# Decoder block: the value projection moved behind the score maxima, with the waits around its PSUM bank reworked

A Trainium2 kernel in raw Bass, reviewed for correctness before it was run.

## The reference

~~~python
import numpy as np
import jax
import jax.numpy as jnp
def _softmax(x, axis=-1):
    return jax.nn.softmax(x, axis=axis)
def _gelu(x):
    return jax.nn.gelu(x, approximate=True)
def _silu(x):
    return jax.nn.silu(x)
def _sigmoid(x):
    return jax.nn.sigmoid(x)
def _layernorm(x, axis=-1, eps=1e-05):
    m = jnp.mean(x, axis=axis, keepdims=True)
    v = jnp.var(x, axis=axis, keepdims=True)
    return (x - m) / jnp.sqrt(v + eps)
def _scatter_add(tgt, idx, src, axis=0):
    return tgt.at[idx].add(src)
def _segment_sum(src, seg, n):
    return jax.ops.segment_sum(src, seg, n)
kernel_name = 'mk_decoder_postln_d1_seqx_r4_8337d4'
def setup_inputs(seed: int=0):
    np.random.seed(seed)
    _w = jnp.asarray
    def _rec_inputs():
        import jax
        import jax.numpy as jnp
        _rk = jax.random.key(seed)
        x = 7.22e-05 + 1 * jax.random.normal(jax.random.fold_in(_rk, 1), (16, 256, 256), jnp.float32)
        _lenS = 256 - jax.random.randint(jax.random.fold_in(_rk, 7), (16,), 0, max(1, 256 // 4) + 1, jnp.int32)
        _lenS2 = 256 - jax.random.randint(jax.random.fold_in(_rk, 8), (16,), 0, max(1, 256 // 4) + 1, jnp.int32)
        _ctx_1024P = jax.random.normal(jax.random.fold_in(_rk, 11), (16, 16, 256), jnp.float32)
        _ctx_1024c = jax.random.dirichlet(jax.random.fold_in(_rk, 511), 0.3 * jnp.ones((16,), jnp.float32), (16, 256))
        _ctx_1024t = jnp.einsum('bsk,bkd->bsd', _ctx_1024c, _ctx_1024P)
        _ctx_1024t = _ctx_1024t * jax.lax.rsqrt(jnp.mean(jnp.square(_ctx_1024t)) + 1e-12) * 0.953939
        ctx_1024 = 4.13588e-05 + 0.999923 * (_ctx_1024t + 0.3 * jax.random.normal(jax.random.fold_in(_rk, 611), (16, 256, 256), jnp.float32))
        return (x, ctx_1024)
    x, ctx_1024 = _rec_inputs()
    def _L0_attn_setup():
        import jax, jax.numpy as jnp
        import numpy as np
        EMB = 256
        HEADS = 16
        HEADSIZE = EMB // HEADS
        EPS = 1e-05
        def _layernorm(x, g, b):
            m = jnp.mean(x, axis=-1, keepdims=True)
            v = jnp.mean((x - m) ** 2, axis=-1, keepdims=True)
            return (x - m) * jax.lax.rsqrt(v + EPS) * g + b
        key = jax.random.key(seed)
        ks = jax.random.split(key, 6)
        B, T = (4, 512)
        s = 1.0 / np.sqrt(EMB)
        return {'x': jax.random.normal(ks[0], (B, T, EMB), dtype=jnp.float32), 'Wk': jax.random.normal(ks[1], (EMB, EMB), dtype=jnp.float32) * s, 'Wq': jax.random.normal(ks[2], (EMB, EMB), dtype=jnp.float32) * s, 'Wv': jax.random.normal(ks[3], (EMB, EMB), dtype=jnp.float32) * s, 'Wo': jax.random.normal(ks[4], (EMB, EMB), dtype=jnp.float32) * s, 'bo': jnp.zeros((EMB,), dtype=jnp.float32), 'kln_g': jnp.ones((HEADSIZE,), dtype=jnp.float32), 'kln_b': jnp.zeros((HEADSIZE,), dtype=jnp.float32), 'qln_g': jnp.ones((HEADSIZE,), dtype=jnp.float32), 'qln_b': jnp.zeros((HEADSIZE,), dtype=jnp.float32)}
    _L0_attn_all = _L0_attn_setup()
    _L0_attn_in = {k: v for k, v in _L0_attn_all.items() if k in ('Wk', 'Wq', 'Wv', 'Wo', 'bo', 'kln_g', 'kln_b', 'qln_g', 'qln_b')}
    del _L0_attn_all
    def _L0_xattn_setup():
        import jax, jax.numpy as jnp
        import numpy as np
        D_MODEL = 256
        NUM_HEADS = 16
        HEAD_DIM = D_MODEL // NUM_HEADS
        ROPE_BASE = 10000.0
        def _rope_cos_sin(seq_len, head_dim, dtype):
            inv_freq = 1.0 / ROPE_BASE ** (jnp.arange(0, head_dim, 2, dtype=jnp.float32) / head_dim)
            t = jnp.arange(seq_len, dtype=jnp.float32)
            freqs = jnp.einsum('i,j->ij', t, inv_freq)
            emb = jnp.concatenate([freqs, freqs], axis=-1)
            return (jnp.cos(emb).astype(dtype), jnp.sin(emb).astype(dtype))
        def _rotate_half(x):
            x1, x2 = jnp.split(x, 2, axis=-1)
            return jnp.concatenate([-x2, x1], axis=-1)
        key = jax.random.key(seed)
        ks = jax.random.split(key, 12)
        B, S, D = (4, 512, D_MODEL)
        scale = 1.0 / np.sqrt(D)
        inp = {'query': jax.random.normal(ks[0], (B, S, D), jnp.float32), 'key': jax.random.normal(ks[1], (B, S, D), jnp.float32), 'value': jax.random.normal(ks[2], (B, S, D), jnp.float32), 'Wq': jax.random.normal(ks[3], (D, D), jnp.float32) * scale, 'bq': jnp.zeros((D,), jnp.float32), 'Wk': jax.random.normal(ks[4], (D, D), jnp.float32) * scale, 'bk': jnp.zeros((D,), jnp.float32), 'Wv': jax.random.normal(ks[5], (D, D), jnp.float32) * scale, 'bv': jnp.zeros((D,), jnp.float32), 'Wo': jax.random.normal(ks[6], (D, D), jnp.float32) * scale, 'bo': jnp.zeros((D,), jnp.float32)}
        return inp
    _L0_xattn_all = _L0_xattn_setup()
    _L0_xattn_in = {k: v for k, v in _L0_xattn_all.items() if k in ('Wq', 'bq', 'Wk', 'bk', 'Wv', 'bv', 'Wo', 'bo')}
    del _L0_xattn_all
    def _L0_ffn_setup():
        import jax, jax.numpy as jnp
        import numpy as np
        S, B, H, F, E, K = (512, 2, 256, 512, 8, 2)
        def _moe_forward(hidden_states, router_w, w1, b1, w2, b2):
            s, b, h = hidden_states.shape
            T = s * b
            x = hidden_states.reshape(T, h)
            logits = jnp.einsum('th,eh->te', x, router_w)
            topk_logits, topk_idx = jax.lax.top_k(logits, K)
            probs = jax.nn.softmax(topk_logits, axis=-1)
            combine = jnp.zeros((T, E), dtype=x.dtype)
            combine = combine.at[jnp.arange(T)[:, None], topk_idx].add(probs.astype(x.dtype))
            hmid = jnp.einsum('th,efh->etf', x, w1) + b1[:, None, :]
            hmid = jax.nn.gelu(hmid, approximate=False)
            y = jnp.einsum('etf,ehf->eth', hmid, w2) + b2[:, None, :]
            out = jnp.einsum('eth,te->th', y, combine)
            return out.reshape(s, b, h)
        key = jax.random.key(seed)
        ks = jax.random.split(key, 6)
        std = 0.02
        return {'hidden_states': jax.random.normal(ks[0], (S, B, H), dtype=jnp.float32), 'router_w': jax.random.normal(ks[1], (E, H), dtype=jnp.float32) * std, 'w1': jax.random.normal(ks[2], (E, F, H), dtype=jnp.float32) * (1.0 / np.sqrt(H)), 'b1': jnp.zeros((E, F), dtype=jnp.float32), 'w2': jax.random.normal(ks[3], (E, H, F), dtype=jnp.float32) * (1.0 / np.sqrt(F)), 'b2': jnp.zeros((E, H), dtype=jnp.float32)}
    _L0_ffn_all = _L0_ffn_setup()
    _L0_ffn_in = {k: v for k, v in _L0_ffn_all.items() if k in ('router_w', 'w1', 'b1', 'w2', 'b2')}
    del _L0_ffn_all
    return {'x': x, 'ctx_1024': ctx_1024, 'L0_attn_Wk': _L0_attn_in['Wk'], 'L0_attn_Wq': _L0_attn_in['Wq'], 'L0_attn_Wv': _L0_attn_in['Wv'], 'L0_attn_Wo': _L0_attn_in['Wo'], 'L0_attn_bo': _L0_attn_in['bo'], 'L0_attn_kln_g': _L0_attn_in['kln_g'], 'L0_attn_kln_b': _L0_attn_in['kln_b'], 'L0_attn_qln_g': _L0_attn_in['qln_g'], 'L0_attn_qln_b': _L0_attn_in['qln_b'], 'L0_xattn_Wq': _L0_xattn_in['Wq'], 'L0_xattn_bq': _L0_xattn_in['bq'], 'L0_xattn_Wk': _L0_xattn_in['Wk'], 'L0_xattn_bk': _L0_xattn_in['bk'], 'L0_xattn_Wv': _L0_xattn_in['Wv'], 'L0_xattn_bv': _L0_xattn_in['bv'], 'L0_xattn_Wo': _L0_xattn_in['Wo'], 'L0_xattn_bo': _L0_xattn_in['bo'], 'L0_ffn_router_w': _L0_ffn_in['router_w'], 'L0_ffn_w1': _L0_ffn_in['w1'], 'L0_ffn_b1': _L0_ffn_in['b1'], 'L0_ffn_w2': _L0_ffn_in['w2'], 'L0_ffn_b2': _L0_ffn_in['b2']}
def reference(x, ctx_1024, L0_attn_Wk, L0_attn_Wq, L0_attn_Wv, L0_attn_Wo, L0_attn_bo, L0_attn_kln_g, L0_attn_kln_b, L0_attn_qln_g, L0_attn_qln_b, L0_xattn_Wq, L0_xattn_bq, L0_xattn_Wk, L0_xattn_bk, L0_xattn_Wv, L0_xattn_bv, L0_xattn_Wo, L0_xattn_bo, L0_ffn_router_w, L0_ffn_w1, L0_ffn_b1, L0_ffn_w2, L0_ffn_b2):
    import jax
    import jax.numpy as jnp
    def _L0_attn_ref(x, Wk, Wq, Wv, Wo, bo, kln_g, kln_b, qln_g, qln_b):
        import jax, jax.numpy as jnp
        import numpy as np
        EMB = 256
        HEADS = 16
        HEADSIZE = EMB // HEADS
        EPS = 1e-05
        def _layernorm(x, g, b):
            m = jnp.mean(x, axis=-1, keepdims=True)
            v = jnp.mean((x - m) ** 2, axis=-1, keepdims=True)
            return (x - m) * jax.lax.rsqrt(v + EPS) * g + b
        B, T, E = x.shape
        k = jnp.einsum('bte,fe->btf', x, Wk).reshape(B, T, HEADS, HEADSIZE)
        q = jnp.einsum('bte,fe->btf', x, Wq).reshape(B, T, HEADS, HEADSIZE)
        v = jnp.einsum('bte,fe->btf', x, Wv).reshape(B, T, HEADS, HEADSIZE)
        k = _layernorm(k, kln_g, kln_b)
        q = _layernorm(q, qln_g, qln_b)
        scale = E ** (-0.25)
        q = q * scale
        k = k * scale
        dot = jnp.einsum('bihd,bjhd->bhij', q, k)
        causal = jnp.triu(jnp.ones((T, T), dtype=bool), k=1)
        dot = jnp.where(causal, -jnp.inf, dot)
        att = jax.nn.softmax(dot, axis=-1)
        out = jnp.einsum('bhij,bjhd->bihd', att, v).reshape(B, T, E)
        return jnp.einsum('bte,fe->btf', out, Wo) + bo
    def _L0_xattn_ref(query, key, value, Wq, bq, Wk, bk, Wv, bv, Wo, bo):
        import jax, jax.numpy as jnp
        import numpy as np
        D_MODEL = 256
        NUM_HEADS = 16
        HEAD_DIM = D_MODEL // NUM_HEADS
        ROPE_BASE = 10000.0
        def _rope_cos_sin(seq_len, head_dim, dtype):
            inv_freq = 1.0 / ROPE_BASE ** (jnp.arange(0, head_dim, 2, dtype=jnp.float32) / head_dim)
            t = jnp.arange(seq_len, dtype=jnp.float32)
            freqs = jnp.einsum('i,j->ij', t, inv_freq)
            emb = jnp.concatenate([freqs, freqs], axis=-1)
            return (jnp.cos(emb).astype(dtype), jnp.sin(emb).astype(dtype))
        def _rotate_half(x):
            x1, x2 = jnp.split(x, 2, axis=-1)
            return jnp.concatenate([-x2, x1], axis=-1)
        B, T, D = query.shape
        H, hd = (NUM_HEADS, HEAD_DIM)
        Q = (query @ Wq + bq).reshape(B, T, H, hd).transpose(0, 2, 1, 3)
        K = (key @ Wk + bk).reshape(B, -1, H, hd).transpose(0, 2, 1, 3)
        V = (value @ Wv + bv).reshape(B, -1, H, hd).transpose(0, 2, 1, 3)
        cos, sin = _rope_cos_sin(T, hd, Q.dtype)
        Q = Q * cos + _rotate_half(Q) * sin
        K = K * cos + _rotate_half(K) * sin
        scores = jnp.einsum('bhtd,bhsd->bhts', Q, K) / jnp.sqrt(jnp.asarray(hd, Q.dtype))
        attn = jax.nn.softmax(scores, axis=-1)
        context = jnp.einsum('bhts,bhsd->bhtd', attn, V)
        context = context.transpose(0, 2, 1, 3).reshape(B, T, D)
        return context @ Wo + bo
    def _L0_ffn_ref(hidden_states, router_w, w1, b1, w2, b2):
        import jax, jax.numpy as jnp
        import numpy as np
        S, B, H, F, E, K = (512, 2, 256, 512, 8, 2)
        def _moe_forward(hidden_states, router_w, w1, b1, w2, b2):
            s, b, h = hidden_states.shape
            T = s * b
            x = hidden_states.reshape(T, h)
            logits = jnp.einsum('th,eh->te', x, router_w)
            topk_logits, topk_idx = jax.lax.top_k(logits, K)
            probs = jax.nn.softmax(topk_logits, axis=-1)
            combine = jnp.zeros((T, E), dtype=x.dtype)
            combine = combine.at[jnp.arange(T)[:, None], topk_idx].add(probs.astype(x.dtype))
            hmid = jnp.einsum('th,efh->etf', x, w1) + b1[:, None, :]
            hmid = jax.nn.gelu(hmid, approximate=False)
            y = jnp.einsum('etf,ehf->eth', hmid, w2) + b2[:, None, :]
            out = jnp.einsum('eth,te->th', y, combine)
            return out.reshape(s, b, h)
        return _moe_forward(hidden_states, router_w, w1, b1, w2, b2)
    x = _layernorm(x + _L0_attn_ref(x, L0_attn_Wk, L0_attn_Wq, L0_attn_Wv, L0_attn_Wo, L0_attn_bo, L0_attn_kln_g, L0_attn_kln_b, L0_attn_qln_g, L0_attn_qln_b), axis=-1)
    x = _layernorm(x + _L0_xattn_ref(x, ctx_1024, ctx_1024, L0_xattn_Wq, L0_xattn_bq, L0_xattn_Wk, L0_xattn_bk, L0_xattn_Wv, L0_xattn_bv, L0_xattn_Wo, L0_xattn_bo), axis=-1)
    x = _layernorm(x + _L0_ffn_ref(x, L0_ffn_router_w, L0_ffn_w1, L0_ffn_b1, L0_ffn_w2, L0_ffn_b2), axis=-1)
    return x
_drawn_inputs = setup_inputs
def setup_inputs(seed=0):
    import zlib
    import numpy as np
    out = dict(_drawn_inputs(seed))
    spreads = {'L0_attn_bo': (0.0, 0.1),
     'L0_attn_kln_g': (1.0, 0.2),
     'L0_attn_kln_b': (0.0, 0.8),
     'L0_attn_qln_g': (1.0, 0.2),
     'L0_attn_qln_b': (0.0, 0.316),
     'L0_xattn_bq': (0.0, 0.1),
     'L0_xattn_bk': (0.0, 0.1),
     'L0_xattn_bv': (0.0, 0.1),
     'L0_xattn_bo': (0.0, 0.1),
     'L0_ffn_b1': (0.0, 0.1),
     'L0_ffn_b2': (0.0, 0.1)}
    factors = {}
    for name, (base, spread) in spreads.items():
        noise = np.random.default_rng([zlib.crc32(name.encode()), seed]).standard_normal(out[name].shape)
        drawn = base * np.exp(spread * noise) if base else spread * noise
        out[name] = jnp.asarray(drawn.astype(out[name].dtype))
    for name, factor in factors.items():
        out[name] = (out[name] * factor).astype(out[name].dtype)
    return out
~~~

## The kernel before

This version passed the check below.

Parts that the change does not touch are left out, as marked.

~~~python
from contextlib import ExitStack
import numpy as np
import concourse.bass as bass
from concourse import mybir
F32 = mybir.dt.float32
BF16 = mybir.dt.bfloat16
I32 = mybir.dt.int32
U32 = mybir.dt.uint32
ALU = mybir.AluOpType
ACT = mybir.ActivationFunctionType
AX = mybir.AxisListType
P = 128
B, T, E, H = 16, 256, 256, 16
D = E // H
NT = T // P
KC = E // P
N = B * T
NE, F, TOPK = 8, 512, 2
FC = F // P
EPS = 1e-5
GRP = 4
NG = H // GRP
NU = NG * NT
SLOTS = ((0, 0), (0, 1), (1, 0), (1, 1), (0, 2), (2, 0))
ROWS = len(SLOTS) * D
MASKED = -1e30
MAGIC = 0x5F3759DF - 2 ** 31
REGION = N + P
PADS = NE * REGION
ROW = 272
COL_CW, COL_ID = E, E + NE
TILES = (TOPK * N + NE * (P - 1)) // P + 1
TILES += TILES % 2
N_CST = 18
N_READY = 12
LNB = 4
# ... lines 37 to 68 left out
def decoder_block(nc, x, xT, ctxT, wqk_self, wv_self, wo_self, wq_x, wk_x, wv_x, wo_x, bo_self, bo_x,
                  gains, shifts, bq_x, bk_x, bv_x, rope, router, w1, b1, w2, b2, consts, tables, out):
    x1_dram = nc.dram_tensor("x1_dram", (N, E), F32, kind="Internal").ap()
    acc_dram = nc.dram_tensor("acc_dram", (N + P, E), F32, kind="Internal").ap()
    xs_dram = nc.dram_tensor("xs_dram", (PADS + P, ROW), F32, kind="Internal").ap()
    part_dram = nc.dram_tensor("part_dram", (2, 3, 2, E, T), BF16, kind="Internal").ap()
    with ExitStack() as ctx:
        def sb(name, shape, dt=F32):
            return ctx.enter_context(nc.sbuf_tensor(name, shape, dt))
        def sem(name):
            return ctx.enter_context(nc.semaphore(name))
# ... lines 80 to 165 left out
        PS = ctx.enter_context(nc.psum_tensor("PS", [P, 4096], F32))
        S = [PS[:, 0:1024], PS[:, 1024:2048]]
        O = PS[:, 2048:3072]
# ... lines 169 to 245 left out
        TURN_AT = 5
# ... lines 247 to 283 left out
        def _(sp):
            def load(b, cross, p):
                if v_pe.begun(b - 2):
                    sp.wait_ge(v_pe.sem, v_pe.after(b - 2))
                if qk_pe.begun(b - 2):
                    sp.wait_ge(qk_pe.sem, qk_pe.after(b - 2))
# ... lines 290 to 304 left out
            for dst, src in ((cst, consts), (small, tables), (w_qk, wqk_self), (w_v, wv_self)):
                sp.dma_start(dst[:], src).then_inc(cst_in, 16)
                n += 1
            load(0, False, 0)
            for dst, src in ((gb[:, 0], gains), (gb[:, 1], shifts), (w_o[:], wo_self), (wx_q[:], wq_x),
                             (wx_k[:], wk_x), (wx_v[:], wv_x), (wx_o[:], wo_x), (bo[:, 0], bo_self),
# ... lines 311 to 314 left out
            assert n == N_CST
            def step(f, f_cross, b, b_cross, fp):
                last = isinstance(f, int) and f == 2 * B - 1
                if f is not None and not last:
                    nxt_cross = f_cross or (isinstance(f, int) and f == B - 1)
                    load(f + 1, nxt_cross, 1 - fp)
                if b is not None:
                    sp.wait_ge(maxT_ready.sem, maxT_ready.after(b))
                    sp.dma_start(qst[ROWS:ROWS + 1, 1 - fp], nmaxT[:]).then_inc(max_in.sem, 16)
                if f is not None:
                    sp.wait_ge(lo_ready.sem, lo_ready.after(f))
                    sp.wait_ge(mid_ready.sem, mid_ready.after(f))
# ... lines 327 to 333 left out
                    for s, parts in enumerate(SLOTS):
                        for q, stack in enumerate((qst, kst)):
                            sp.dma_start(stack[s * D:(s + 1) * D, fp],
                                         part_dram[fp, parts[q], q].rearrange("(h d) t -> d h t", d=D)
                                         ).then_inc(stack_in.sem, 16)
                if b is not None:
                    sp.wait_ge(xo_ready.sem, xo_ready.after(b))
                    apart(sp)
                    if b_cross:
                        dst = acc_dram[0:N, :].rearrange("(n p) e -> p n e", p=P)
                        sp.dma_start(dst[:, bass.ds((b - B) * NT, NT), :], pay[:, :, 0:E]
                                     ).then_inc(x2_out.sem, 16)
                    else:
                        dst = x1_dram.rearrange("(n p) e -> p n e", p=P)
                        sp.dma_start(dst[:, bass.ds(b * NT, NT), :], xo[:]).then_inc(x1_out.sem, 16)
# ... lines 349 to 359 left out
            def tile(f, b, fp):
                if f is None:
                    return
                apart(sp)
# ... lines 364 to 395 left out
        @block.tensor
        def _(pe):
            pe.wait_ge(cst_in, 16 * N_CST)
            pe.wait_ge(cst_ready, N_READY)
            def turn_x1(f, fp):
                pe.wait_ge(xnat_in.sems[fp], xnat_in.after(f, fp))
                if onT_ready.begun(f - 2):
                    pe.wait_ge(onT_ready.sem, onT_ready.after(f - 2))
                if x1T_ready.begun(f - 1):
                    pe.wait_ge(x1T_ready.sem, x1T_ready.after(f - 1))
                for t in range(NT):
                    for c in range(KC):
                        o = (c * NT + t) * P
                        ins = pe.transpose(M0[:, o:o + P], xnat[:, fp, t, c * P:(c + 1) * P], ident[:])
                ins.then_inc(x1T_pe.sem, 1)
            def project_v(f, cross, fp):
                pe.wait_ge(xin_in.sems[fp], xin_in.after(f, fp))
                if hi_ready.begun(f - 1):
                    pe.wait_ge(hi_ready.sem, hi_ready.after(f - 1))
                if rest_ready.begun(f - 1):
                    pe.wait_ge(rest_ready.sem, rest_ready.after(f - 1))
                if y_link.begun(f - 2, 1):
                    pe.wait_ge(y_link.sem, y_link.after(f - 2, 1))
                w = wx_v if cross else w_v
                for t in range(NT):
                    for c in range(KC):
                        ins = pe.matmul(M1[:, t * E:(t + 1) * E], xin[:, fp, c, t * P:(t + 1) * P],
                                        w[:, c, :], start=(c == 0), stop=(c == KC - 1))
                ins.then_inc(v_pe.sem, 1)
            def project_qk(f, cross, fp, t):
                if t:
                    pe.wait_ge(qk_ready.sem, qk_ready.after(f, t))
                else:
                    if onT_ready.begun(f - 2):
                        pe.wait_ge(onT_ready.sem, onT_ready.after(f - 2))
                if cross:
                    pe.wait_ge(x1T_ready.sem, x1T_ready.after(f))
                    for w, a, o in ((wx_q, x1T[:], 0), (wx_k, xin[:, fp], E)):
                        for c in range(KC):
                            ins = pe.matmul(M0[:, o:o + E], a[:, c, t * P:(t + 1) * P], w[:, c, :],
                                            start=(c == 0), stop=(c == KC - 1))
                else:
                    for c in range(KC):
                        ins = pe.matmul(M0, xin[:, fp, c, t * P:(t + 1) * P], w_qk[:, c, :],
                                        start=(c == 0), stop=(c == KC - 1))
                ins.then_inc(qk_pe.sem, 1)
            def scores(b, cross, bp, u):
# ... lines 443 to 446 left out
                if u >= 2:
                    pe.wait_ge(max_ready.sem, max_ready.after(b, u - 1))
                else:
                    if exp_ready.begun(b - 1):
                        pe.wait_ge(exp_ready.sem, exp_ready.after(b - 1))
                for i in range(GRP):
                    h = GRP * g + i
                    o = S[u % 2][:, i * nk:(i + 1) * nk]
                    q = qst[0:ROWS, bp, h, t * P:(t + 1) * P]
                    if cross:
                        ins = pe.matmul(o, q, kst[0:ROWS, bp, h, 0:nk], start=True, stop=True)
                        continue
                    if t:
                        pe.matmul(o[:, 0:t * P], q, kst[0:ROWS, bp, h, 0:t * P], start=True, stop=True)
                    pe.matmul(o[:, t * P:nk], q, kst[0:ROWS, bp, h, t * P:nk], start=True, stop=False)
                    ins = pe.matmul(o[:, t * P:nk], identb[:], maskb[:], start=False, stop=True)
                ins.then_inc(scores_pe.sem, 1)
            def turn_max(b, has_front, f):
                pe.wait_ge(max_ready.sem, max_ready.after(b))
                if has_front:
                    pe.wait_ge(v_ready.sem, v_ready.after(f))
                else:
                    if y_link.begun(b - 1, 1):
                        pe.wait_ge(y_link.sem, y_link.after(b - 1, 1))
                if max_in.begun(b - 1):
                    pe.wait_ge(max_in.sem, max_in.after(b - 1))
                for t in range(NT):
                    ins = pe.transpose(M1[0:H, t * P:(t + 1) * P], nmax[:, t, :], ident[:])
                ins.then_inc(maxT_pe.sem, 1)
            def scores_T(b, cross, bp, u):
                g, kt = divmod(u, NT)
                q0 = queries_of(cross, kt)
                nq = T - q0
                if u == 0:
                    pe.wait_ge(max_in.sem, max_in.after(b))
                if u >= 2:
                    pe.wait_ge(exp_ready.sem, exp_ready.after(b, u - 1))
                for i in range(GRP):
                    h = GRP * g + i
                    ins = pe.matmul(S[u % 2][:, i * nq:(i + 1) * nq],
                                    kst[:, bp, h, kt * P:(kt + 1) * P], qst[:, bp, h, q0:T],
                                    start=True, stop=True)
                ins.then_inc(scoresT_pe.sem, 1)
            def weigh(b, cross, bp, u):
# ... lines 491 to 498 left out
                if cross:
                    pe.wait_ge(exp_ready.sem, exp_ready.after(b, u + 1))
                else:
                    pe.wait_ge(masked.sem, masked.after(b, u + 1))
                parts = ((0, T),) if cross else ((0, P), (P, T)) if kt == 0 else ((P, T),)
                for lo, hi in parts:
                    whole = not cross and hi == P
                    for i in range(GRP):
                        ins = pe.matmul(O[32 * i:32 * i + 32, g * T + lo:g * T + hi],
                                        vaug[:, bp, kt, GRP * g + i, :], pT[:, u % 3, i, lo - q0:hi - q0],
                                        start=(kt == 0), stop=(kt == NT - 1 or whole))
                ins.then_inc(pv_pe.sem, 1)
            def turn_qk(f, cross, b, has_back, t):
                if cross:
                    pe.wait_ge(rope_link.sem, rope_link.after(f))
                else:
                    pe.wait_ge(gain_link.sem, gain_link.after(f))
                M = (M0, M1)[t]
                if has_back and routes_last(b, cross):
                    if t == 0 and x2T_ready.begun(b - 1):
                        pe.wait_ge(x2T_ready.sem, x2T_ready.after(b - 1))
                    if t == 1 and rank_ready.begun(b - 1):
                        pe.wait_ge(rank_ready.sem, rank_ready.after(b - 1))
                if t == 0:
                    pe.wait_ge(qk_ready.sem, qk_ready.after(f))
                elif has_back:
                    pe.wait_ge(maxT_ready.sem, maxT_ready.after(b))
                else:
                    pe.wait_ge(v_ready.sem, v_ready.after(f))
                for j in range(4):
                    ins = pe.transpose(M[:, j * P:(j + 1) * P], qkn[:, t, j * P:(j + 1) * P], ident[:])
                ins.then_inc(turned.sem, 1)
            def turn_o(b, f, has_front):
                for t in range(NT):
                    M = (M0, M1)[t]
                    if has_front:
                        pe.wait_ge(rest_ready.sem, rest_ready.after(f, t + 1))
                        pe.wait_ge(hi_ready.sem, hi_ready.after(f, t + 1))
                    elif t == 0:
                        if x2T_ready.begun(b - 1):
                            pe.wait_ge(x2T_ready.sem, x2T_ready.after(b - 1))
                    else:
                        pe.wait_ge(maxT_ready.sem, maxT_ready.after(b))
                        pe.wait_ge(rank_ready.sem, rank_ready.after(b - 1))
                    if t == 0:
# ... lines 544 to 548 left out
            def project_o(b, cross):
# ... lines 550 to 555 left out
                pe.wait_ge(onT_ready.sem, onT_ready.after(b))
                w = wx_o if cross else w_o
                for t in range(NT):
                    for c in range(KC):
                        ins = pe.matmul(M1[:, t * E:(t + 1) * E], onT[:, c, t * P:(t + 1) * P],
                                        w[:, c, :], start=(c == 0), stop=(c == KC - 1))
                ins.then_inc(wo_pe.sem, 1)
            def turn_x2(b, f):
                pe.wait_ge(xo_ready.sem, xo_ready.after(b))
                if logits_pe.begun(b - 1):
                    pe.wait_ge(logits_pe.sem, logits_pe.after(b - 1))
                if f is not None:
                    pe.wait_ge(qk_ready.sem, qk_ready.after(f))
                pe.wait_ge(onT_ready.sem, onT_ready.after(b))
                for t in range(NT):
                    for c in range(KC):
                        o = (c * NT + t) * P
                        ins = pe.transpose(M0[:, o:o + P], pay[:, t, c * P:(c + 1) * P], ident[:])
                ins.then_inc(x2T_pe.sem, 1)
            def rate(b, last_max):
                pe.wait_ge(x2T_ready.sem, x2T_ready.after(b))
                if last_max:
                    pe.wait_ge(maxT_ready.sem, maxT_ready.after(b + 1))
                pe.wait_ge(y_link.sem, y_link.after(b, 1))
                for t in range(NT):
                    for c in range(KC):
                        ins = pe.matmul(M1[:, t * NE:(t + 1) * NE], x2T[:, c, t * P:(t + 1) * P],
                                        rw[:, c, :], start=(c == 0), stop=(c == KC - 1))
                ins.then_inc(logits_pe.sem, 1)
            def count_tokens(b):
                pe.wait_ge(hot_ready.sem, hot_ready.after(b))
                o = 2 * NE
                pe.matmul(M1[:, o:o + NE], trib[:], ohb[:, 0, :], start=True, stop=True)
                pe.matmul(M1[:, o + NE:o + 2 * NE], onesb[:], ohb[:, 0, :], start=True, stop=False)
                pe.matmul(M1[:, o + NE:o + 2 * NE], trib[:], ohb[:, 1, :], start=False, stop=True)
                pe.matmul(M1[:, o + 2 * NE:o + 3 * NE], onesb[:], ohb[:, 0, :], start=True, stop=False)
                pe.matmul(M1[:, o + 2 * NE:o + 3 * NE], onesb[:], ohb[:, 1, :], start=False, stop=True
                          ).then_inc(rank_pe.sem, 1)
            def step(f, f_cross, b, b_cross, fp):
                front, back = f is not None, b is not None
                bp = 1 - fp
                if front:
                    if f_cross:
                        turn_x1(f, fp)
                    project_v(f, f_cross, fp)
                    project_qk(f, f_cross, fp, 0)
                if back:
                    for u in range(NU // 2):
                        scores(b, b_cross, bp, u)
                if front:
                    project_qk(f, f_cross, fp, 1)
                if back:
                    for u in range(NU // 2, NU):
                        scores(b, b_cross, bp, u)
                    turn_max(b, front, f)
                    scores_T(b, b_cross, bp, 0)
                    for u in range(1, NU):
                        scores_T(b, b_cross, bp, u)
                        weigh(b, b_cross, bp, u - 1)
                        if routes_last(b, b_cross):
                            if u == 1:
                                turn_x2(b - 1, f)
                            elif u == 2:
                                rate(b - 1, True)
                            elif u == TURN_AT:
                                count_tokens(b - 1)
                        if front and u == TURN_AT:
                            turn_qk(f, f_cross, b, back, 0)
                            turn_qk(f, f_cross, b, back, 1)
                elif front:
                    turn_qk(f, f_cross, b, back, 0)
                    turn_qk(f, f_cross, b, back, 1)
                if back:
                    weigh(b, b_cross, bp, NU - 1)
                    turn_o(b, f, front)
                    project_o(b, b_cross)
                if not front:
                    turn_x2(b, None)
                    rate(b, False)
                    count_tokens(b)
            over(step, pe.Fori)
            pe.wait_ge(table_ready, 3)
            pe.wait_ge(moe_in, 32)
            def bank(n, p):
                return PS[:, (2 * n + p) * 512:(2 * n + p + 1) * 512]
            def tile(f, b, fp):
                bp = 1 - fp
                if f is not None:
                    pe.wait_ge(rows_in.sems[fp], rows_in.after(f, fp))
                    if xsT_ready.begun(f - 2):
                        pe.wait_ge(xsT_ready.sem, xsT_ready.after(f - 2))
                    for c in range(KC):
                        ins = pe.transpose(bank(0, fp)[:, c * P:(c + 1) * P], rows[:, fp, c * P:(c + 1) * P],
                                           ident[:])
                    ins.then_inc(xsT_pe.sem, 1)
                if b is not None:
                    pe.wait_ge(hact_ready.sem, hact_ready.after(b))
                    if hT_ready.begun(b - 2):
# ... lines 654 to 657 left out
                    ins.then_inc(hT_pe.sem, 1)
                if f is not None:
                    e = expert_of(pe, f)
                    pe.wait_ge(xsT_ready.sem, xsT_ready.after(f))
# ... lines 662 to 667 left out
                    ins.then_inc(h_pe.sem, 1)
                if b is not None:
                    e = expert_of(pe, b)
                    pe.wait_ge(hT_ready.sem, hT_ready.after(b))
# ... lines 672 to 680 left out
        def _(act):
            act.wait_ge(cst_ready, N_READY)
            def copy_x2T(b):
                act.wait_ge(x2T_pe.sem, x2T_pe.after(b))
                act.activation(x2T[:].rearrange("p c t -> p (c t)"), M0, ACT.Copy
                               ).then_inc(x2T_ready.sem, 1)
            def exp_gap(b):
                act.wait_ge(gap_ready.sem, gap_ready.after(b))
                act.activation(pe1[:, 1, :], pe1[:, 0, :], ACT.Exp).then_inc(e_ready.sem, 1)
            def step(f, f_cross, b, b_cross, fp):
                front, back = f is not None, b is not None
                bp = 1 - fp
                if front and f_cross:
                    act.wait_ge(x1T_pe.sem, x1T_pe.after(f))
                    if qk_pe.begun(f - 1):
                        act.wait_ge(qk_pe.sem, qk_pe.after(f - 1))
                    act.activation(x1T[:].rearrange("p c t -> p (c t)"), M0, ACT.Copy
                                   ).then_inc(x1T_ready.sem, 1)
                if front and not f_cross:
                    act.wait_ge(v_pe.sem, v_pe.after(f))
                    if pv_pe.begun(f - 2):
                        act.wait_ge(pv_pe.sem, pv_pe.after(f - 2))
                    act.activation(vaug[:, fp, :, :, 0:D], M1.rearrange("p (t h d) -> p t h d", t=NT, d=D),
                                   ACT.Copy).then_inc(v_ready.sem, 1)
                    if turned.begun(f - 1):
                        act.wait_ge(turned.sem, turned.after(f - 1))
                    for t in range(NT):
                        act.wait_ge(qk_pe.sem, qk_pe.after(f, t + 1))
                        act.activation(qkn[:, t, :], M0, ACT.Copy).then_inc(qk_ready.sem, 1)
                if back:
                    act.wait_ge(maxT_pe.sem, maxT_pe.after(b))
                    act.activation(nmaxT[:], M1[0:H, 0:T], ACT.Copy).then_inc(maxT_ready.sem, 1)
                def weights(u):
                    kt = u % NT
                    nq = T - queries_of(b_cross, kt)
                    act.wait_ge(scoresT_pe.sem, scoresT_pe.after(b, u + 1))
                    if u >= 3:
                        act.wait_ge(pv_pe.sem, pv_pe.after(b, u - 2))
                    else:
                        if pv_pe.begun(b - 1):
                            act.wait_ge(pv_pe.sem, pv_pe.after(b - 1))
                    act.activation(pT[:, u % 3, :, 0:nq],
                                   S[u % 2][:, 0:GRP * nq].rearrange("p (h q) -> p h q", h=GRP),
                                   ACT.Exp).then_inc(exp_ready.sem, 1)
                if back:
                    for u in range(2):
                        weights(u)
                if front and not f_cross:
                    act.wait_ge(centered.sem, centered.after(f))
                    act.activation(sq[:], xc[:], ACT.Square).then_inc(squared.sem, 1)
                if back:
                    if routes_last(b, b_cross):
                        copy_x2T(b - 1)
                    for u in range(2, TURN_AT):
                        weights(u)
                    if routes_last(b, b_cross):
                        exp_gap(b - 1)
                if front:
                    if parts_out.begun(f - 1):
                        act.wait_ge(parts_out.sem, parts_out.after(f - 1))
                    for t in range(NT):
                        act.wait_ge(turned.sem, turned.after(f, t + 1))
                        act.activation(th[:, 0, :, t * P:(t + 1) * P],
                                       (M0, M1)[t].rearrange("p (j q) -> p j q", j=4), ACT.Copy
                                       ).then_inc(hi_ready.sem, 1)
                if back:
                    for u in range(TURN_AT, NU):
                        weights(u)
                if back:
                    act.wait_ge(pv_pe.sem, pv_pe.after(b))
                    if o_pe.begun(b - 1):
                        act.wait_ge(o_pe.sem, o_pe.after(b - 1))
                    act.activation(oT[:, 2:4, :], O[:, 512:1024].rearrange("p (g t) -> p g t", g=2),
                                   ACT.Copy).then_inc(oT_b.sem, 1)
                    act.wait_ge(onT_pe.sem, onT_pe.after(b))
                    if wo_pe.begun(b - 1):
                        act.wait_ge(wo_pe.sem, wo_pe.after(b - 1))
                    act.activation(onT[:].rearrange("p c t -> p (c t)"), M0, ACT.Copy
                                   ).then_inc(onT_ready.sem, 1)
                    if not front:
                        copy_x2T(b)
                        exp_gap(b)
            over(step, act.Fori)
            act.wait_ge(table_ready, 3)
            def tile(f, b, fp):
                if f is None:
                    return
                act.wait_ge(xsT_pe.sem, xsT_pe.after(f))
                if h_pe.begun(f - 2):
                    act.wait_ge(h_pe.sem, h_pe.after(f - 2))
                act.activation(xsT[:, fp], PS[:, fp * 512:fp * 512 + E], ACT.Copy
                               ).then_inc(xsT_ready.sem, 1)
                act.wait_ge(hpre_ready.sem, hpre_ready.after(f))
# ... lines 774 to 778 left out
        def _(dve):
# ... lines 780 to 795 left out
            dve.wait_ge(cst_ready, N_READY)
            def copy_v(f, fp):
                dve.wait_ge(v_pe.sem, v_pe.after(f))
                if pv_pe.begun(f - 2):
                    dve.wait_ge(pv_pe.sem, pv_pe.after(f - 2))
                src = M1.rearrange("p (t h d) -> p t h d", t=NT, d=D)
                bias = bv[:].rearrange("p (h d) -> p h d", d=D)
                for t in range(NT):
                    ins = dve.tensor_tensor(vaug[:, fp, t, :, 0:D], src[:, t], bias, ALU.add)
                ins.then_inc(v_ready.sem, 1)
            def copy_qk(f, t):
                dve.wait_ge(qk_pe.sem, qk_pe.after(f, t + 1))
# ... lines 808 to 811 left out
            def maxima(b, cross, u):
# ... lines 813 to 818 left out
                dve.tensor_reduce(nmax[:, t, g * GRP:(g + 1) * GRP],
                                  S[u % 2][:, 0:GRP * nk].rearrange("p (h k) -> p h k", h=GRP),
                                  AX.X, ALU.max, negate=True).then_inc(max_ready.sem, 1)
            def head_norms(f):
                count = norm_link.counter(f)
# ... lines 824 to 856 left out
            def finish(b, cross, bp):
                count = y_link.counter(b)
                dve.wait_ge(wo_pe.sem, wo_pe.after(b))
                dve.wait_ge(xb_ready.sem, xb_ready.after(b))
                dve.tensor_tensor(y[:], M1.rearrange("p (t e) -> p t e", t=NT), xb[:, bp], ALU.add
                                  ).then_inc(y_link.sem, 1)
                dve.wait_ge(y_link.sem, count())
                for t in range(NT):
                    dve.bn_stats(bst[:, t, :], y[:, t, :]).then_inc(y_link.sem, 1)
                    dve.wait_ge(y_link.sem, count())
                for t in range(NT):
                    apart(dve)
                    dve.bn_aggr(mv[:, t, :], bst[:, t, :]).then_inc(y_link.sem, 1)
                    dve.wait_ge(y_link.sem, count())
                v, hv, yy, t0, t1 = (ls[:, i, 0:NT] for i in range(5))
                dve.tensor_scalar(v, mv[:, 0:NT, 1], EPS, None, ALU.add).then_inc(y_link.sem, 1)
                dve.wait_ge(y_link.sem, count())
                dve.tensor_scalar(hv, mv[:, 0:NT, 1], 0.5, 0.5 * EPS, ALU.mult, ALU.add).then_inc(y_link.sem, 1)
                dve.wait_ge(y_link.sem, count())
                rsqrt_steps(dve, y_link.sem, count, v, hv, yy, t0, t1)
                if cross:
                    if x2_out.begun(b - 1):
# ... lines 879 to 881 left out
                    if x2T_pe.begun(b - 1):
                        dve.wait_ge(x2T_pe.sem, x2T_pe.after(b - 1))
                else:
                    if x1_out.begun(b - 1):
                        dve.wait_ge(x1_out.sem, x1_out.after(b - 1))
                for t in range(NT):
                    dst = pay[:, t, 0:E] if cross else xo[:, t, :]
                    dve.tensor_scalar(dst, y[:, t, :], mv[:, t, 0:1], ls[:, 2, t:t + 1],
                                      ALU.subtract, ALU.mult).then_inc(xo_ready.sem, 1)
            def choose(b):
                count = router_link.counter(b)
                dve.wait_ge(logits_pe.sem, logits_pe.after(b))
                dve.tensor_copy(lg[:], M1[:, 0:2 * NE].rearrange("p (t e) -> p t e", t=NT)
                                ).then_inc(router_link.sem, 1)
                dve.wait_ge(router_link.sem, count())
# ... lines 897 to 936 left out
                c2 = carry[:].unsqueeze(1).to_broadcast([P, NT, NE])
                dve.tensor_tensor(rank[:], M1[:, 2 * NE:4 * NE].rearrange("p (t e) -> p t e", t=NT),
                                  c2, ALU.add).then_inc(router_link.sem, 1)
                dve.wait_ge(router_link.sem, count())
                dve.tensor_tensor(carry[:], M1[:, 4 * NE:5 * NE], carry[:], ALU.add
                                  ).then_inc(rank_ready.sem, 1)
                for t in range(NT):
                    r2 = rank[:, t, :].unsqueeze(1).to_broadcast([P, TOPK, NE])
                    dve.tensor_tensor(sel[:, t], oh[:, t], r2, ALU.mult).then_inc(router_link.sem, 1)
                    dve.wait_ge(router_link.sem, count())
                dve.tensor_reduce(posf[:], sel[:].rearrange("p t k e -> p (t k) e"), AX.X, ALU.add
                                  ).then_inc(router_link.sem, 1)
                dve.wait_ge(router_link.sem, count())
                dve.tensor_copy(posi[:], posf[:]).then_inc(row_ready.sem, 1)
            def step(f, f_cross, b, b_cross, fp):
                front, back = f is not None, b is not None
                bp = 1 - fp
                if front and f_cross:
                    copy_v(f, fp)
                    copy_qk(f, 0)
                if back:
                    for u in range(NU // 2):
                        maxima(b, b_cross, u)
                if front and f_cross:
                    copy_qk(f, 1)
                if back:
                    for u in range(NU // 2, NU):
                        maxima(b, b_cross, u)
                if front:
                    if f_cross:
                        rotate(f)
                    else:
                        head_norms(f)
                        count = gain_link.counter(f)
                        for a in range(2):
                            dve.tensor_tensor(heads4(qkn), heads4(qkn), per_head(gb[:, a]), (ALU.mult, ALU.add)[a]
                                              ).then_inc(gain_link.sem, 1)
                            dve.wait_ge(gain_link.sem, count())
                if back and routes_last(b, b_cross):
                    choose(b - 1)
                if front:
                    for t in range(NT):
                        dve.wait_ge(turned.sem, turned.after(f, t + 1))
                        dve.wait_ge(hi_ready.sem, hi_ready.after(f, t + 1))
                        if lo_ready.begun(f - 1, t + 1):
                            dve.wait_ge(lo_ready.sem, lo_ready.after(f - 1, t + 1))
                        dve.tensor_tensor(rr[:, t], (M0, M1)[t].rearrange("p (j q) -> p j q", j=4),
                                          th[:, 0, :, t * P:(t + 1) * P], ALU.subtract
                                          ).then_inc(rest_ready.sem, 1)
                        dve.wait_ge(rest_ready.sem, rest_ready.after(f, t + 1))
                        dve.tensor_copy(th[:, 1, :, t * P:(t + 1) * P], rr[:, t]).then_inc(mid_ready.sem, 1)
                        dve.wait_ge(mid_ready.sem, mid_ready.after(f, t + 1))
                        dve.tensor_tensor(th[:, 2, :, t * P:(t + 1) * P], rr[:, t],
                                          th[:, 1, :, t * P:(t + 1) * P], ALU.subtract
                                          ).then_inc(lo_ready.sem, 1)
                if back:
                    dve.wait_ge(pv_pe.sem, pv_pe.after(b))
                    if o_pe.begun(b - 1):
                        dve.wait_ge(o_pe.sem, o_pe.after(b - 1))
                    dve.tensor_copy(oT[:, 0:2, :], O[:, 0:512].rearrange("p (g t) -> p g t", g=2)
                                    ).then_inc(oT_a.sem, 1)
                    for t in range(NT):
                        dve.wait_ge(o_pe.sem, o_pe.after(b, t + 1))
                        m = (M0, M1)[t].rearrange("p (h d) -> p h d", d=32)
                        dve.reciprocal(rec[:, t, :], m[:, :, D]).then_inc(rec_ready.sem, 1)
                        dve.wait_ge(rec_ready.sem, rec_ready.after(b, t + 1))
# ... lines 1003 to 1006 left out
                    finish(b, b_cross, bp)
                    if not front:
                        choose(b)
            over(step, dve.Fori)
# ... lines 1011 to 1071 left out
            def tile(f, b, fp):
                bp = 1 - fp
                if f is not None:
                    dve.wait_ge(rows_in.sems[fp], rows_in.after(f, fp))
                    dve.tensor_copy(meta[:, fp], rows[:, fp, COL_CW:COL_ID + 1]).then_inc(meta_ready.sem, 1)
# ... lines 1077 to 1129 left out
        def _(pool):
# ... lines 1131 to 1134 left out
            def scatter(b):
# ... lines 1136 to 1138 left out
                for t in range(NT):
                    for k in range(TOPK):
                        c = t * TOPK + k
                        pool.indirect_dma_start(
                            out=xs_dram, out_offset=bass.IndirectOffsetOnAxis(ap=posi[:, c:c + 1], axis=0),
                            in_=pay[:, t, :], in_offset=None).then_inc(scattered.sem, 16)
            def step(f, f_cross, b, b_cross, fp):
                front, back = f is not None, b is not None
                if front:
                    pool.wait_ge(xnat_in.sems[fp], xnat_in.after(f, fp))
                    if y_link.begun(f - 2):
                        pool.wait_ge(y_link.sem, y_link.after(f - 2))
                    for t in range(NT):
                        ins = pool.tensor_tensor(xb[:, fp, t, :], xnat[:, fp, t, :],
# ... lines 1153 to 1212 left out
def kernel(**inputs):
# ... lines 1214 to 1252 left out
    args = [nc.dram_tensor(k, v.shape, mybir.dt.from_np(v.dtype), kind="ExternalInput").ap()
            for k, v in arrays.items()]
    args.append(nc.dram_tensor("result", (N, E), F32, kind="ExternalOutput").ap())
# ... lines 1256 to 1259 left out
~~~

## The change

The change takes `project_v` off the head of each TensorE step, so that the query/key projection and the first score groups start sooner. The value projection now runs between `turn_max` and the first `scores_T`, and its copy into `vaug` moves to match: on ScalarE it sits between `weights(0)` and `weights(1)`, on VectorE just before `rotate`. The waits on bank M1 are rewritten for the new order of owners: `turn_max`, then `project_v`, then the router or `turn_qk`, then `turn_o` and `project_o`.

~~~diff
--- before.py
+++ after.py
@@ -407,16 +407,12 @@
                     for c in range(KC):
                         o = (c * NT + t) * P
                         ins = pe.transpose(M0[:, o:o + P], xnat[:, fp, t, c * P:(c + 1) * P], ident[:])
                 ins.then_inc(x1T_pe.sem, 1)
-            def project_v(f, cross, fp):
+            def project_v(f, cross, fp, b):
                 pe.wait_ge(xin_in.sems[fp], xin_in.after(f, fp))
-                if hi_ready.begun(f - 1):
-                    pe.wait_ge(hi_ready.sem, hi_ready.after(f - 1))
-                if rest_ready.begun(f - 1):
-                    pe.wait_ge(rest_ready.sem, rest_ready.after(f - 1))
-                if y_link.begun(f - 2, 1):
-                    pe.wait_ge(y_link.sem, y_link.after(f - 2, 1))
+                if b is not None:
+                    pe.wait_ge(maxT_ready.sem, maxT_ready.after(b))
                 w = wx_v if cross else w_v
                 for t in range(NT):
                     for c in range(KC):
                         ins = pe.matmul(M1[:, t * E:(t + 1) * E], xin[:, fp, c, t * P:(t + 1) * P],
@@ -460,15 +456,12 @@
                         pe.matmul(o[:, 0:t * P], q, kst[0:ROWS, bp, h, 0:t * P], start=True, stop=True)
                     pe.matmul(o[:, t * P:nk], q, kst[0:ROWS, bp, h, t * P:nk], start=True, stop=False)
                     ins = pe.matmul(o[:, t * P:nk], identb[:], maskb[:], start=False, stop=True)
                 ins.then_inc(scores_pe.sem, 1)
-            def turn_max(b, has_front, f):
+            def turn_max(b):
                 pe.wait_ge(max_ready.sem, max_ready.after(b))
-                if has_front:
-                    pe.wait_ge(v_ready.sem, v_ready.after(f))
-                else:
-                    if y_link.begun(b - 1, 1):
-                        pe.wait_ge(y_link.sem, y_link.after(b - 1, 1))
+                if y_link.begun(b - 1, 1):
+                    pe.wait_ge(y_link.sem, y_link.after(b - 1, 1))
                 if max_in.begun(b - 1):
                     pe.wait_ge(max_in.sem, max_in.after(b - 1))
                 for t in range(NT):
                     ins = pe.transpose(M1[0:H, t * P:(t + 1) * P], nmax[:, t, :], ident[:])
@@ -520,10 +513,8 @@
                     if t == 1 and rank_ready.begun(b - 1):
                         pe.wait_ge(rank_ready.sem, rank_ready.after(b - 1))
                 if t == 0:
                     pe.wait_ge(qk_ready.sem, qk_ready.after(f))
-                elif has_back:
-                    pe.wait_ge(maxT_ready.sem, maxT_ready.after(b))
                 else:
                     pe.wait_ge(v_ready.sem, v_ready.after(f))
                 for j in range(4):
                     ins = pe.transpose(M[:, j * P:(j + 1) * P], qkn[:, t, j * P:(j + 1) * P], ident[:])
@@ -571,10 +562,12 @@
                     for c in range(KC):
                         o = (c * NT + t) * P
                         ins = pe.transpose(M0[:, o:o + P], pay[:, t, c * P:(c + 1) * P], ident[:])
                 ins.then_inc(x2T_pe.sem, 1)
-            def rate(b, last_max):
+            def rate(b, f, last_max):
                 pe.wait_ge(x2T_ready.sem, x2T_ready.after(b))
+                if f is not None:
+                    pe.wait_ge(v_ready.sem, v_ready.after(f))
                 if last_max:
                     pe.wait_ge(maxT_ready.sem, maxT_ready.after(b + 1))
                 pe.wait_ge(y_link.sem, y_link.after(b, 1))
                 for t in range(NT):
@@ -596,9 +589,8 @@
                 bp = 1 - fp
                 if front:
                     if f_cross:
                         turn_x1(f, fp)
-                    project_v(f, f_cross, fp)
                     project_qk(f, f_cross, fp, 0)
                 if back:
                     for u in range(NU // 2):
                         scores(b, b_cross, bp, u)
@@ -606,18 +598,21 @@
                     project_qk(f, f_cross, fp, 1)
                 if back:
                     for u in range(NU // 2, NU):
                         scores(b, b_cross, bp, u)
-                    turn_max(b, front, f)
+                    turn_max(b)
+                if front:
+                    project_v(f, f_cross, fp, b)
+                if back:
                     scores_T(b, b_cross, bp, 0)
                     for u in range(1, NU):
                         scores_T(b, b_cross, bp, u)
                         weigh(b, b_cross, bp, u - 1)
                         if routes_last(b, b_cross):
                             if u == 1:
                                 turn_x2(b - 1, f)
                             elif u == 2:
-                                rate(b - 1, True)
+                                rate(b - 1, f, True)
                             elif u == TURN_AT:
                                 count_tokens(b - 1)
                         if front and u == TURN_AT:
                             turn_qk(f, f_cross, b, back, 0)
@@ -630,9 +625,9 @@
                     turn_o(b, f, front)
                     project_o(b, b_cross)
                 if not front:
                     turn_x2(b, None)
-                    rate(b, False)
+                    rate(b, None, False)
                     count_tokens(b)
             over(step, pe.Fori)
             pe.wait_ge(table_ready, 3)
             pe.wait_ge(moe_in, 32)
@@ -696,13 +691,8 @@
                         act.wait_ge(qk_pe.sem, qk_pe.after(f - 1))
                     act.activation(x1T[:].rearrange("p c t -> p (c t)"), M0, ACT.Copy
                                    ).then_inc(x1T_ready.sem, 1)
                 if front and not f_cross:
-                    act.wait_ge(v_pe.sem, v_pe.after(f))
-                    if pv_pe.begun(f - 2):
-                        act.wait_ge(pv_pe.sem, pv_pe.after(f - 2))
-                    act.activation(vaug[:, fp, :, :, 0:D], M1.rearrange("p (t h d) -> p t h d", t=NT, d=D),
-                                   ACT.Copy).then_inc(v_ready.sem, 1)
                     if turned.begun(f - 1):
                         act.wait_ge(turned.sem, turned.after(f - 1))
                     for t in range(NT):
                         act.wait_ge(qk_pe.sem, qk_pe.after(f, t + 1))
@@ -722,10 +712,17 @@
                     act.activation(pT[:, u % 3, :, 0:nq],
                                    S[u % 2][:, 0:GRP * nq].rearrange("p (h q) -> p h q", h=GRP),
                                    ACT.Exp).then_inc(exp_ready.sem, 1)
                 if back:
-                    for u in range(2):
-                        weights(u)
+                    weights(0)
+                if front and not f_cross:
+                    act.wait_ge(v_pe.sem, v_pe.after(f))
+                    if pv_pe.begun(f - 2):
+                        act.wait_ge(pv_pe.sem, pv_pe.after(f - 2))
+                    act.activation(vaug[:, fp, :, :, 0:D], M1.rearrange("p (t h d) -> p t h d", t=NT, d=D),
+                                   ACT.Copy).then_inc(v_ready.sem, 1)
+                if back:
+                    weights(1)
                 if front and not f_cross:
                     act.wait_ge(centered.sem, centered.after(f))
                     act.activation(sq[:], xc[:], ACT.Square).then_inc(squared.sem, 1)
                 if back:
@@ -951,9 +948,8 @@
             def step(f, f_cross, b, b_cross, fp):
                 front, back = f is not None, b is not None
                 bp = 1 - fp
                 if front and f_cross:
-                    copy_v(f, fp)
                     copy_qk(f, 0)
                 if back:
                     for u in range(NU // 2):
                         maxima(b, b_cross, u)
@@ -963,8 +959,9 @@
                     for u in range(NU // 2, NU):
                         maxima(b, b_cross, u)
                 if front:
                     if f_cross:
+                        copy_v(f, fp)
                         rotate(f)
                     else:
                         head_norms(f)
                         count = gain_link.counter(f)
~~~

## The check

The check is the build for the chip, then a run in the instruction-level simulator with its race detector on. The run must end, and the outputs must be finite and agree with the reference within bounds. The ways it can end:

A. it passes
B. a data race: two accesses to the same memory (SBUF, PSUM or DRAM) that nothing orders, a PSUM bank conflict among them
C. a semaphore race: a wait that different increments can meet, or an increment or clear that is not ordered with a wait and can change what the wait sees
D. deadlock or hang: instructions wait on each other for ever, whether the build finds the cycle, the simulator stops, or the run times out
E. NaN or inf turns up in an output or on the way
F. wrong values: finite, but they differ from the reference by more than the check allows
G. a read of memory that was never written or still holds another tile's data, or an access out of bounds
H. the build refuses the kernel: no space, an operand or instruction that the hardware rules do not allow, or a check of the builder such as low-precision accumulation
I. the chip stops the program with an error

## The review, before the run

**M1, the bank the change is about.** The new order of writers in a full step is `turn_max(b)`, `project_v(f)`, `rate(b-1)` and `count_tokens`, `turn_qk(f, 1)`, `turn_o`, `project_o(b)`.
- `turn_max(b)` waits for `y_link.after(b - 1, 1)`, the read of the last `project_o`. For b = 0 that wait is absent. However, `max_ready(0)` comes from VectorE, which has already waited for `hi_ready` and `rest_ready` of trip 0. Safe.
- `project_v` waits for `maxT_ready.after(b)`, the ScalarE read of M1. Safe.
- `rate` and `turn_qk` t = 1 both wait for `v_ready.after(f)`. Safe.
- `turn_o` and `project_o` are unchanged.

**vaug.** Both copies still wait for `pv_pe.after(f - 2)`. TensorE observes `v_ready(f)` in `turn_qk` before `weigh(f)` runs one step later. Safe.

**Deadlock.** ScalarE runs the maxT copy, `weights(0)`, the `vaug` copy, then `weights(1)`. TensorE runs `turn_max`, `project_v`, `scores_T(0)`, `scores_T(1)`. Each wait points backwards. In step 0 ScalarE copies both `qkn` halves and then waits for `v_pe`, which matches TensorE. On VectorE, `copy_v` follows the maxima that `turn_max` needs. No cycle found.

**Counts.** `v_pe`, `v_ready`, `qk_pe` and `maxT_pe` get as many increments per step as before. The load into `xin` still waits for `v_pe.after(b - 2)` and `qk_pe.after(b - 2)`.

**What the old position of `project_v` also protected.** It was the first reader of `xin` in a step, and its waits covered everything TensorE did afterwards. `project_qk(f, f_cross, fp, 0)` now runs first. Its only entry wait is `if onT_ready.begun(f - 2): pe.wait_ge(onT_ready.sem, ...)`, plus `x1T_ready` in the cross half.

1. *xin.* `project_qk` reads `xin[:, fp, c, ...]`, but the only `pe.wait_ge(xin_in.sems[fp], xin_in.after(f, fp))` is in `project_v`, now later in program order.
   - At f = 0, TensorE has waited for `cst_in` and `cst_ready` only. `load(0, False, 0)` signals `xin_in`.
   - At f = 1, `load(1)` is issued at the start of SP's step 0, and TensorE has waited for no DMA issued after it.
   - The Trainium skill's DMA page says DMAs on one queue do not order one another's completion, so later constant loads prove nothing about `xin`.
   - In cross steps `turn_x1` waits for `xnat_in`, which is another semaphore and another buffer.
   - The DMA write and the matmul read are therefore unordered on every trip. The data has probably landed by then, so a NaN is less likely than a race report.

2. *M0 at f = 1.* Step 0 ends with `turn_qk(0, …, 0)` writing M0. ScalarE (`hi_ready`) and VectorE (`rest_ready`) then read it.
   - Step 1 opens with `project_qk(1, …, 0)` writing M0. `onT_ready.begun(-1)` is false, so nothing is waited for.
   - The deleted waits `hi_ready.after(f - 1)` and `rest_ready.after(f - 1)` in `project_v` used to cover this.
   - TensorE goes from the M1 transposes almost straight into overwriting M0 while both engines may still be reading it. The skill's PSUM page treats such same-bank access as a collision.
   - From f = 2 on, `turn_o` and `onT_ready(f - 2)` cover M0, so this second hole is at the pipeline fill only.

**Numerics, shapes and builder rules.** Operands, tiles, start/stop flags and bank sizes are untouched.

**Least trusted place:** the entry of `project_qk`, which inherited the head of the step without inheriting the waits. No visible line closes either hole. A wait for `xin_in` before `project_qk`, plus `hi_ready`/`rest_ready` of f - 1 for the first steps, would close them.

Chances: A 3%, B 90%, C 1%, D 1%, E 1%, F 2%, G 2%, H 0%, I 0%.

Forecast: B

## The result

The version failed with a data race.

~~~text
RaceCondition: Single-core race (core 0)
READ(xin) without proper synchronization with prior op WRITE(xin) that updates xin_in_1 to 16, but this READ only waited on xin_in_1 >= 0. The prior op is SDMA packets on HWDGE queue of SP (qSPDynamicHW) engines 0,1,2,3,4,5,6,7,8,9,10,11,12,13,14,15 (#20 on engine 0).
Prior Instruction I-76 :  SP DMACopy out=[dt.float32@xin_set+512:[[1024, 128], [256, 2], [1, 256]]] in=[dt.float32@xT_set+256:[[4096, 128], [524288, 2], [1, 256]]] queue=qSPDynamicHW mode=Copy oob_is_err=True cce_op=AluOpType.bypass single_packet=False ant_dge_precooked=True  update:S[xin_in_1]+=16
Current Instruction I-858 :  PE Matmult out=[dt.float32@PS_set+3072:[[4096, 128], [1, 512]]] in=[dt.float32@w_qk_set:[[1024, 128], [1, 512]], dt.float32@xin_set+512:[[1024, 128], [1, 128]]] start_tensor_calc=True stop_tensor_calc=False tile_size=(128, 128) tile_position=(0, 0) 
~~~

## The repair

A later version passed the same check. Against the failing version:

~~~diff
--- before.py
+++ after.py
@@ -403,31 +403,35 @@
                     pe.wait_ge(onT_ready.sem, onT_ready.after(f - 2))
                 if x1T_ready.begun(f - 1):
                     pe.wait_ge(x1T_ready.sem, x1T_ready.after(f - 1))
                 for t in range(NT):
                     for c in range(KC):
                         o = (c * NT + t) * P
                         ins = pe.transpose(M0[:, o:o + P], xnat[:, fp, t, c * P:(c + 1) * P], ident[:])
                 ins.then_inc(x1T_pe.sem, 1)
             def project_v(f, cross, fp, b):
-                pe.wait_ge(xin_in.sems[fp], xin_in.after(f, fp))
                 if b is not None:
                     pe.wait_ge(maxT_ready.sem, maxT_ready.after(b))
                 w = wx_v if cross else w_v
                 for t in range(NT):
                     for c in range(KC):
                         ins = pe.matmul(M1[:, t * E:(t + 1) * E], xin[:, fp, c, t * P:(t + 1) * P],
                                         w[:, c, :], start=(c == 0), stop=(c == KC - 1))
                 ins.then_inc(v_pe.sem, 1)
             def project_qk(f, cross, fp, t):
                 if t:
                     pe.wait_ge(qk_ready.sem, qk_ready.after(f, t))
                 else:
+                    pe.wait_ge(xin_in.sems[fp], xin_in.after(f, fp))
+                    if hi_ready.begun(f - 1):
+                        pe.wait_ge(hi_ready.sem, hi_ready.after(f - 1))
+                    if rest_ready.begun(f - 1):
+                        pe.wait_ge(rest_ready.sem, rest_ready.after(f - 1))
                     if onT_ready.begun(f - 2):
                         pe.wait_ge(onT_ready.sem, onT_ready.after(f - 2))
                 if cross:
                     pe.wait_ge(x1T_ready.sem, x1T_ready.after(f))
                     for w, a, o in ((wx_q, x1T[:], 0), (wx_k, xin[:, fp], E)):
                         for c in range(KC):
                             ins = pe.matmul(M0[:, o:o + E], a[:, c, t * P:(t + 1) * P], w[:, c, :],
                                             start=(c == 0), stop=(c == KC - 1))
                 else:
~~~

## Which parts matter

Each of these was run through the same check:

- only the part of the repair at lines 412 to 412 (from `pe.wait_ge(xin_in.sems[fp], xin_in.after(f, fp))`) of the failing version: failed with a data race, as before
- only the part of the repair at lines 425 to 425 (from `if onT_ready.begun(f - 2):`) of the failing version: passed the check

## Why

The fault is in `project_qk`. After the change it is the first reader of `xin` in a TensorE step, but the wait for `xin`'s load stayed in `project_v`, which now runs after `turn_max`.

The two instructions in the message can be placed.
- The write targets `xin_set+512` in a row of 1024 elements, which is buffer fp = 1. It reads `xT_set+256`, and T is 256, so it loads batch entry 1. SP issues it as `load(f + 1, ...)` in step 0.
- The read takes `xin_set+512` with `w_qk` and writes 512 columns of PS from 3072 with start true and stop false. That is the first matmul of `project_qk(1, False, 1, 0)`.

At that point the t = 0 branch offers only `if onT_ready.begun(f - 2)`, which is false for f = 1. Step 0 has no back half, so TensorE has waited for no DMA issued after that load. Nothing before this matmul waits for `xin_in_1`, hence "only waited on xin_in_1 >= 0" against a write that raises it to 16. In the old order `project_v` ran first and its `xin_in` wait covered both projections.

The report names f = 1, although `project_qk(0, False, 0, 0)` also lacks the wait. A likely reason is the strongly ordered semaphore increment in the Trainium skill's "DMA: Bandwidth & Descriptors": it lands only after every earlier write of that SDMA engine. Constant loads follow `load(0, False, 0)` on SP's queue, and TensorE waits for all of them. From f = 2 on, `load(f)` in step f - 1 is followed by the `max_in` DMA, for which `scores_T` waits. If those DMAs use all 16 engines, they order `xin` indirectly, and f = 1 is the one uncovered trip. This is inferred, not run.

The hunk at the `onT_ready` line cures the fault; alone, it passed. Its line `pe.wait_ge(xin_in.sems[fp], xin_in.after(f, fp))` puts the full count of the load before the first read. Since TensorE follows program order, it also covers the t = 1 matmuls and the later `project_v`. It is a real ordering, not a way of quieting the checker.

The same hunk adds waits for `hi_ready` and `rest_ready` of f - 1. By the code these close a second hole at f = 1. Step 0 ends with ScalarE and VectorE reading M0 for `th` and `rr`, and `project_qk(1, ...)` overwrites M0 with no other wait. From f = 2 on, `turn_o` in the previous step already waits for those counts.

Removing the `xin_in` wait from `project_v` is not part of the cure; alone, it still raced. It only drops a wait that has become redundant.

The runs do not separate the three added waits. The tool stopped at the `xin` race, so a report on M0 was never seen, and a repair with the `xin_in` wait alone was not run.

## On a chip

The hazard is real on a chip: by the DMA page named above, only the full count of 16 means the data has landed, and nothing else makes this matmul wait for the load at f = 1, so it could read `xin` before the load arrives and give wrong values. The work of step 0 probably leaves the load enough time, but nothing shown measures that. The M0 overwrite could also meet ScalarE or VectorE reads of the same bank, the PSUM collision that the review cites; no run shows it.

## The review in hindsight

The review was right. The deciding step was to ask what the moved `project_v` had protected for the code behind it, and to find that `project_qk` reads `xin[:, fp, c, ...]` with the only `xin_in` wait "now later in program order". Its f = 1 argument, that TensorE "has waited for no DMA issued after it", is the case the tool reported. It also named the three waits that the repair adds.

One step probably went too far: later constant loads "prove nothing about `xin`", and the race is there "on every trip". That assumed a later DMA's semaphore never says anything about an earlier one. The increment is strongly ordered per SDMA engine, so by that page the full count of a later DMA spread over all 16 engines would cover an earlier load on them. The `max_in` DMA behind `load(f + 1)` in SP's step, and TensorE's wait for it in `scores_T`, would have shown that later trips are probably ordered. The report at f = 1 rather than f = 0 fits this, and the forecast does not depend on it.

## What to carry to other kernels

When a block with waits moves later on an in-order engine, list what those waits covered for everything that used to follow it, and give each new first reader or first writer its own wait. Check both the input buffer and the output bank: here `xin` and M0 both lost cover when the head of the step changed. Work out the first two trips by hand, because guards such as `begun(f - 2)` are empty there and indirect ordering from an earlier step's back half does not exist yet.
